# A change to a kernel

A Trainium2 kernel in raw Bass. Each change is traced through the code before it is run; then its result is given, and at the end why.

## The inputs

From the reference program:

~~~python
kernel_name = 'mk_prb_d1_jaxref_r4_9d34b8'
_drawn_inputs = setup_inputs
def setup_inputs(seed: int=0):
    np.random.seed(seed)
    _w = jnp.asarray
    def _L0_attn_setup():
        import jax, jax.numpy as jnp
        import numpy as np
        B, L, C, H, W = (4, 1024, 256, 16, 128)
        D = C // H
        STRIDE = W // 2
        def _local_attention(x, w_qkv, b_qkv, w_out, b_out):
            b, l, c = x.shape
            pad = -l % W
            x = jnp.pad(x, ((0, 0), (0, pad), (0, 0)))
            lp = l + pad
            qkv = (x @ w_qkv + b_qkv).reshape(b, lp, 3, H, D).transpose(2, 0, 3, 1, 4)
            q, k, v = (qkv[0], qkv[1], qkv[2])
            nw = (lp - W) // STRIDE + 1
            idx = jnp.arange(nw)[:, None] * STRIDE + jnp.arange(W)[None, :]
            qw = q[:, :, idx, :]
            kw = k[:, :, idx, :]
            vw = v[:, :, idx, :]
            scores = jnp.einsum('bhnqd,bhnkd->bhnqk', qw, kw) / jnp.sqrt(jnp.float32(D))
            probs = jax.nn.softmax(scores, axis=-1)
            ow = jnp.einsum('bhnqk,bhnkd->bhnqd', probs, vw)
            o = ow.transpose(0, 2, 3, 1, 4).reshape(b, nw * W, c)
            o = o @ w_out + b_out
            return o[:, :l, :]
        key = jax.random.key(seed)
        k0, k1, k2 = jax.random.split(key, 3)
        s = 0.02
        return {'x': jax.random.normal(k0, (B, L, C), jnp.float32), 'w_qkv': jax.random.normal(k1, (C, 3 * C), jnp.float32) * s, 'b_qkv': jnp.zeros((3 * C,), jnp.float32), 'w_out': jax.random.normal(k2, (C, C), jnp.float32) * s, 'b_out': jnp.zeros((C,), jnp.float32)}
    _L0_attn_in = _L0_attn_setup()
    def _L0_ffn_setup():
        import jax, jax.numpy as jnp
        import numpy as np
        TOP_K = 2
        key = jax.random.key(seed)
        k1, k2, k3, k4 = jax.random.split(key, 4)
        B, T, D, H, E = (2, 512, 256, 512, 8)
        x = jax.random.normal(k1, (B, T, D), dtype=jnp.float32)
        w12 = jax.random.normal(k2, (E, 2 * H, D), dtype=jnp.float32) * D ** (-0.5)
        w3 = jax.random.normal(k3, (E, D, H), dtype=jnp.float32) * H ** (-0.5)
        gate_w = jax.random.normal(k4, (E, D), dtype=jnp.float32) * D ** (-0.5)
        return {'x': x, 'w12': w12, 'w3': w3, 'gate_w': gate_w}
    _L0_ffn_in = _L0_ffn_setup()
    _d = {'L0_attn_x': _L0_attn_in['x'], 'L0_attn_w_qkv': _L0_attn_in['w_qkv'], 'L0_attn_b_qkv': _L0_attn_in['b_qkv'], 'L0_attn_w_out': _L0_attn_in['w_out'], 'L0_attn_b_out': _L0_attn_in['b_out'], 'L0_ffn_w12': _L0_ffn_in['w12'], 'L0_ffn_w3': _L0_ffn_in['w3'], 'L0_ffn_gate_w': _L0_ffn_in['gate_w']}
    _x0 = _d['L0_attn_x']
    _d['L0_attn_x'] = jax.random.normal(jax.random.fold_in(jax.random.key(seed), 1), (8, 512, 256), dtype=_x0.dtype)
    del _x0
    return _d
def setup_inputs(seed=0):
    import zlib
    import numpy as np
    out = dict(_drawn_inputs(seed))
    spreads = {'L0_attn_b_qkv': (0.0, 0.285), 'L0_attn_b_out': (0.0, 0.1)}
    factors = {'L0_attn_w_qkv': 7.014}
    for name, (base, spread) in spreads.items():
        noise = np.random.default_rng([zlib.crc32(name.encode()), seed]).standard_normal(out[name].shape)
        drawn = base * np.exp(spread * noise) if base else spread * noise
        out[name] = jnp.asarray(drawn.astype(out[name].dtype))
    for name, factor in factors.items():
        out[name] = (out[name] * factor).astype(out[name].dtype)
    return out
~~~

## The kernel

This version passes the check below. Parts that the changes do not touch are left out, as marked.

~~~python
# ... lines 1 to 4 stand in the diff
BF16 = mybir.dt.bfloat16
F32R = mybir.dt.float32r
I32 = mybir.dt.int32
U32 = mybir.dt.uint32
ALU = mybir.AluOpType
ACT = mybir.ActivationFunctionType
AX_X = mybir.AxisListType.X
P = 128
B, L, D = 8, 512, 256
NC_D = D // P
TB = L // P
NT = B * TB
H, HD = 16, 16
WIN, STRIDE = 128, 64
NWIN = L // WIN
SPAN = STRIDE * (NWIN - 1) + WIN
HH = H // 2
UNITS = 2 * NWIN
HQ = HH // 2
SCALE = float(HD) ** -0.5
E, FH = 8, 512
FC = FH // P
SLOT_TILES = (2 * B * L + E * (P - 1)) // P
XS_TILES = SLOT_TILES + 1
# ... lines 29 to 34 stand in the diff
EPS = 1e-5
BANK = 512
FAR = -3.0e38
ROUND = 1.5 * 2.0 ** 23
Q_LEVELS = (0, 0, 1, 0, 2, 1)
# ... lines 40 to 45 stand in the diff
class Count:
    def __init__(self, start=0, per=0):
        self.base, self.n, self.per = start, 0, per
    def add(self, k=1):
        self.n += k
        return self.base + self.n
    def now(self, less=0):
        return self.base + (self.n - less)
@contextmanager
def loop(eng, times, *counts):
    starts = [c.now() for c in counts]
    with eng.Fori(0, times) as i:
        for c, s in zip(counts, starts):
            c.base, c.n = i * c.per + s, 0
        yield i
        for c in counts:
            assert c.n == c.per, (c.n, c.per)
    for c, s in zip(counts, starts):
        c.base, c.n = s + times * c.per, 0
# ... lines 65 to 67 left out
def layer(nc, x, wqkv, bqk, bv, wout, bout, gate, wexp, out):
    with ExitStack() as ctx:
# ... lines 70 to 74 left out
        def sem(name):
            return ctx.enter_context(nc.semaphore(name))
        xn_dram = nc.dram_tensor("xn_scratch", (B * L, D), F32, kind="Internal").ap()
        ys_dram = nc.dram_tensor("ys_scratch", (DUMP_ROW + SLOT_TILES * P, D), F32, kind="Internal").ap()
        pd_dram = nc.dram_tensor("parts_scratch", (B, NPART, 2, H, HD, SPAN), BF16, kind="Internal").ap()
        xt_dram = nc.dram_tensor("xt_scratch", (B, P, NC_D, SPAN), F32, kind="Internal").ap()
        rows_dram = nc.dram_tensor("rows_scratch", (EXTRA * L, D), F32, kind="Internal").ap()
        WS = shared("WS", [P, 2, 2, 2, NC_D, FH], F32R)
        XN = sb("XN", [P, NT, D])
        WALL = sb("WALL", [P, E * WE])
        QS = sb("QS", [STK, 2, H, SPAN], BF16)
        KS = sb("KS", [STK, 2, H, SPAN], BF16)
        XTS = shared("XTS", [P, 2, 2, NC_D, P], F32R)
        WORK = sb("WORK", [P, 4928])
# ... lines 89 to 105 left out
        EJ = sb("EJ", [1, XS_TILES], I32)
        nq = 4 * SPAN // 2
        PARTS = WORK[:, 0:NPART * nq].bitcast(BF16).rearrange("p (l k t) -> p l k t", l=NPART, k=4)
        at = NPART * nq
# ... lines 110 to 115 left out
        at = 0
# ... lines 117 to 125 left out
        at = NPART * nq + 3 * SPAN + 2 * BANK
        HID = work(2 * FH).rearrange("p (b n) -> p b n", b=2)
        YS = (OSB[:].rearrange("p h d -> p (h d)"), OTS[:].rearrange("p c n -> p (c n)"))
        at = 0
        def temp(n, dt=F32):
            nonlocal at
            at += n
# ... lines 133 to 139 stand in the diff
        BEFORE = temp(P)
        ONES = temp(P)
        STAT = temp(NT * 6).rearrange("p (t s) -> p t s", s=6)
        MEAN, VAR, DIF, STD, RS, TMP = (temp(NT) for _ in range(6))
# ... lines 144 to 151 stand in the diff
        NTL, INCT, BASE = (temp(E) for _ in range(3))
        ONE8 = temp(E)
# ... lines 154 to 161 stand in the diff
        n = E + NT + XS_TILES
        LANE = CF[:, n:n + P]
        KTI = CF[:, n + P:n + P + KT]
        LANE_OWN = CF[:, n + P + KT:n + P + KT + 1]
# ... lines 166 to 176 stand in the diff
        PS = ctx.enter_context(nc.psum_tensor("PS", [P, 8 * BANK], F32))
        def bank(k, n=1):
            return PS[:, k * BANK:(k + n) * BANK]
        S_BANKS = bank(0, 2)
        ST_BANK = (bank(2), bank(3))
        O_BANK, T_BANK, W_BANK, R_BANK = bank(4), bank(5), bank(6), bank(7)
        TOK_BANK = (bank(5), bank(6))
        FIRST_BANK = (bank(2), bank(3), bank(4), bank(7))
        FIRST_STEP = NT // 4
# ... lines 186 to 192 stand in the diff
        consts_made = sem("consts_made")
        var_ready = sem("var_ready")
# ... lines 195 to 201 stand in the diff
        xt_out = sem("xt_out")
        xnt_in = sem("xnt_in")
        bv_ready, bv_full = sem("bv_ready"), sem("bv_full")
# ... lines 205 to 211 left out
        tiles_ready = sem("tiles_ready")
        places_made, tags_made = sem("places_made"), sem("tags_made")
        map_full, map_taken, map_done = sem("map_full"), sem("map_taken"), sem("map_done")
        t_full, t_free = sem("t_full"), sem("t_free")
        w_full, w_free = sem("w_full"), sem("w_free")
        s_full, s_free = sem("s_full"), sem("s_free")
        mh_ready = sem("mh_ready")
        st_full, probs_ready = sem("st_full"), sem("probs_ready")
        o_full, o_free = sem("o_full"), sem("o_free")
        r_full, r_free = sem("r_full"), sem("r_free")
# ... lines 222 to 228 stand in the diff
        xs_in = [sem("xs_in0"), sem("xs_in1")]
        xt_full, xt_high, xt_free = sem("xt_full"), sem("xt_high"), sem("xt_free")
# ... lines 231 to 238 left out
        rest_in = [sem("rest_in0"), sem("rest_in1")]
        extra_in = [sem("extra_in0"), sem("extra_in1")]
# ... lines 241 to 245 left out
        def pair_counts():
            return dict(T=Count(0, 2 * (UNITS + NWIN)), W=Count(0, 2 * 8), S=Count(0, 2 * UNITS),
                        ST=Count(0, 4 * UNITS), O=Count(0, 2 * NWIN), R=Count(0, 2 * NWIN),
                        NB=Count(0, 2), QK=Count(0, 8))
        CONSTS = 22
        PAIR_STEPS = 2 * (UNITS + NWIN + 4 + 3 * NWIN)
        def weights_of(eng, j, half):
            at = eng.value_load(EJ[0:1, bass.ds(j, 1)], min_val=0, max_val=E - 1) * WE
            return WALL[:, bass.ds(at, 2 * NC_D * FH)].rearrange("p (c h n) -> p c h n", c=NC_D, h=2)[:, :, half, :]
        def low_part(eng, j, k, half):
            weights = weights_of(eng, j, half)
            eng.wait_ge(high_ready[half], j + 1)
            eng.tensor_tensor(out=WS[:, 1 - k, half, 1], in0=weights, in1=WS[:, 1 - k, half, 0].bitcast(F32),
                              op=ALU.subtract).then_inc(low_ready[half], 1)
        @block.sync
        def _(sp):
            xv = x.rearrange("(t p) d -> p t d", p=P)
            for g in range(4):
                sp.dma_start(XN[:, 8 * g:8 * g + 8, :], xv[:, 8 * g:8 * g + 8, :]).then_inc(x_in[g], 16)
            nv = xn_dram.rearrange("(t p) d -> p t d", p=P)
            for g in range(4):
# ... lines 267 to 292 stand in the diff
                    sp.wait_ge(w_full, b * 8)
                sp.dma_start(XNT, xt_dram[bass.ds(b + 1, 1)].rearrange("o p c t -> (o p) c t")).then_inc(xnt_in, 16)
            sp.wait_ge(xt_out, 16 * (B - 1))
            load_tokens(0, True)
# ... lines 297 to 311 stand in the diff
                sp.dma_start(ov[:, t, :], XN[:, t, :]).then_inc(out_done, 16)
            for b in range(EXTRA):
                begin(b, b % 2)
                load_tokens(b + 1)
                sp.wait_ge(r_free, (b + 1) * NWIN + 1)
# ... lines 317 to 338 stand in the diff
                sp.dma_start(ov[:, k * TB:(k + 1) * TB, :], XR[:, k * TB:(k + 1) * TB, :]).then_inc(out_done, 16)
            send(LAST)
            sp.wait_ge(out_done, 16 * B)
        @block.gpsimd
        def _(pool):
# ... lines 344 to 381 left out
            def link(ins):
                ins.then_inc(pool_step, 1)
                pool.wait_ge(pool_step, step.add())
# ... lines 385 to 395 left out
            link(pool.tensor_scalar(out=TILE, in0=slots, scalar1=1.0 / P, scalar2=-(P - 1) / (2.0 * P),
                                    op0=ALU.mult, op1=ALU.add))
            link(pool.tensor_scalar(out=TILE, in0=TILE, scalar1=ROUND, scalar2=None, op0=ALU.add, op1=ALU.bypass))
            link(pool.tensor_scalar(out=TILE, in0=TILE, scalar1=-ROUND, scalar2=None, op0=ALU.add, op1=ALU.bypass))
            pool.sem_inc(tiles_ready, 1)
            link(pool.tensor_scalar(out=TMPS, in0=TILE, scalar1=-float(P), scalar2=None, op0=ALU.mult, op1=ALU.bypass))
# ... lines 402 to 412 stand in the diff
            def scatter(j):
                pool.indirect_dma_start(ys_dram, bass.IndirectOffsetOnAxis(SIDX[:, j:j + 1], 0),
                                        YS[j % 2], None).then_inc(y_out[j % 2], 16)
            pool.wait_ge(map_done, 1)
            pool.wait_ge(parts_out, (EXTRA + 1) * PARTS_OUT)
# ... lines 418 to 429 left out
            pool.sem_inc(y_stored, 1)
        @block.scalar
        def _(act):
            c = pair_counts()
            act.dma_start(GW, gate).then_inc(gate_in, 16)
# ... lines 435 to 439 left out
            act.sem_inc(probs_ready, 2)
            act.sem_inc(ht_free, 1)
# ... lines 442 to 444 left out
            def take_part(blk, bk, full, n):
                if blk == 0:
                    wait_some(act, parts_out, c["NB"].now() * PARTS_OUT)
                    c["NB"].add()
# ... lines 449 to 473 stand in the diff
            def exps(u, q):
                act.wait_ge(st_full, c["ST"].add())
                act.activation(PT[:, 2 * (u % 2) + q, :], ST_BANK[q], ACT.Exp, scale=SCALE).then_inc(probs_ready, 1)
            def take_turned():
# ... lines 478 to 489 stand in the diff
                        exps(u, 1)
                    if not (last and u == UNITS - 1):
# ... lines 492 to 498 stand in the diff
                        exps(u + 1, 0)
# ... lines 500 to 510 stand in the diff
                take_turned()
                if not last:
                    exps(0, 1)
            exps(0, 0)
            exps(0, 1)
            for stage in range(2):
                if stage == 0:
# ... lines 518 to 527 stand in the diff
                    weights = weights_of(act, j, half)
                    if used is not None:
                        act.wait_ge((h1_full, h2_full)[half], used)
# ... lines 531 to 537 stand in the diff
                act.wait_ge(probs_ready, c["ST"].now() + 2)
                def take_tanh(j, k):
                    act.wait_ge(h1_full, j + 1)
                    act.activation(HID[:, k, :], bank(2 * k), ACT.Tanh, scale=0.5).then_inc(tanh_ready, 1)
                def take_ht(j):
                    act.wait_ge(ht_full, j + 1)
                    act.activation(HTS, bank(6).rearrange("p (c n) -> p c n", c=FC), ACT.Copy).then_inc(ht_free, 1)
# ... lines 545 to 548 left out
                def take_y(j, k, stored):
                    act.wait_ge(y_full, j + 1)
                    wait_some(act, y_out[k], 16 * stored)
                    act.activation(YS[k], bank(7)[:, 0:D], ACT.Copy).then_inc(ys_ready, 1)
                take_xt(0, 0)
                take_xt(1, 1)
                act.wait_ge(rows_out, 16 * EXTRA)
# ... lines 556 to 575 left out
                act.wait_ge(high_ready[1], XS_TILES)
                act.sem_inc(phase_done, 1)
                act.wait_ge(phase_done, 3)
        @block.vector
        def _(dve):
            c = pair_counts()
            step = Count(0, 0)
            def link(ins):
                ins.then_inc(dve_step, 1)
                dve.wait_ge(dve_step, step.add())
            def tt(o, a, b, op):
                return dve.tensor_tensor(out=o, in0=a, in1=b, op=op)
            def ts(o, a, s1, s2, op0, op1):
                return dve.tensor_scalar(out=o, in0=a, scalar1=s1, scalar2=s2, op0=op0, op1=op1)
            def red(o, a, op, **kw):
                return dve.tensor_reduce(out=o, in_=a, axis=AX_X, op=op, **kw)
            def wide(v, n=E):
                return v.unsqueeze(2).to_broadcast([P, v.shape[1], n])
            for s in (o_free, r_free, w_free, ys_ready):
                dve.sem_inc(s, 1)
            dve.sem_inc(g_done, 2)
            dve.sem_inc(hid_done, 2)
            dve.sem_inc(xt_free, 2)
            def variance(g):
                lo, hi = 8 * g, 8 * g + 8
                dve.wait_ge(x_in[g], 16)
                for t in range(lo, hi):
                    dve.bn_stats(out=STAT[:, t, :], in_=XN[:, t, :]).then_inc(dve_step, 1)
                    step.add()
                dve.wait_ge(dve_step, step.now())
# ... lines 606 to 608 left out
                tt(tmp, ve, vo, ALU.add).then_inc(dve_step, 1)
                step.add()
                tt(mean, me, mo, ALU.add).then_inc(dve_step, 1)
                step.add()
                link(tt(dif, me, mo, ALU.subtract))
                ts(mean, mean, 0.5, None, ALU.mult, ALU.bypass).then_inc(dve_step, 1)
# ... lines 615 to 618 left out
                dve.sem_inc(var_ready, 1)
# ... lines 620 to 636 left out
            dve.wait_ge(consts_made, CONSTS)
            link(dve.tensor_copy(REV, CF[:, 0:E]))
# ... lines 639 to 648 stand in the diff
                if first:
                    link(rest)
                else:
                    rest.then_inc(w_free, 1)
                    dve.wait_ge(w_free, c["W"].now() + 1)
                link(dve.tensor_copy(PARTS[:, 1, blk, :], REST))
                tt(PARTS[:, 2, blk, :], REST, PARTS[:, 1, blk, :], ALU.subtract).then_inc(parts_ready, 1)
            def take_values(n):
                dve.wait_ge(w_full, c["W"].add())
                dve.tensor_copy(VW[:, n, :, 0:HD], W_BANK[:, 0:D].rearrange("p (h d) -> p h d", d=HD)
                                ).then_inc(w_free, 1)
            def route(half):
                ts_ = slice(half * HALF, (half + 1) * HALF)
                def top(scores, most, one_hot):
                    link(red(most, scores, ALU.max))
                    link(tt(EQ[:, ts_, :], scores, wide(most), ALU.is_equal))
                    link(tt(KEY[:, ts_, :], EQ[:, ts_, :], REV.unsqueeze(1).to_broadcast([P, HALF, E]), ALU.mult))
# ... lines 666 to 680 stand in the diff
            for n in range(0, NWIN, 2):
                dve.tensor_copy(VW[:, n:n + 2, :, 0:HD], TOK_BANK[n // 2].rearrange("p (n h d) -> p n h d", n=2, d=HD)
# ... lines 683 to 691 left out
            dve.sem_inc(ranks_taken, 1)
            dve.sem_inc(early_done, 1)
# ... lines 694 to 700 left out
            def take_max():
                wait_some(dve, mh_ready, c["S"].now())
                dve.wait_ge(s_full, c["S"].add())
                red(MNEG[:], S_BANKS.rearrange("p (h k) -> p h k", k=WIN), ALU.max, negate=True).then_inc(s_free, 1)
                dve.wait_ge(s_free, c["S"].now())
                link(dve.tensor_copy(MH[:, 0:HH], MNEG[:]))
                tt(MH[:, HH:2 * HH], MNEG[:], MH[:, 0:HH], ALU.subtract).then_inc(mh_ready, 1)
            def take_negm(k):
                dve.wait_ge(t_full, c["T"].add())
# ... lines 710 to 719 left out
            dve.sem_inc(bases_ready, 1)
# ... lines 721 to 724 left out
            dve.sem_inc(temps_done, 1)
            def norm():
                dve.wait_ge(o_free, c["O"].now() + 1)
# ... lines 728 to 740 left out
            def project(rest, b, n):
                if rest is not None:
# ... lines 743 to 746 left out
                    tt(row(b * TB + n), R_BANK[:, 0:D], total, ALU.add).then_inc(r_free, 1)
                else:
                    dve.wait_ge(r_full, c["R"].add())
                    tt(row(b * TB + n), R_BANK[:, 0:D], BOUT[:], ALU.add).then_inc(r_free, 1)
            def extra(t):
                dve.wait_ge(extra_in[t // TB], 64)
                total = XR[:, t, :]
                link(tt(total, total, XN[:, t, :], ALU.add))
# ... lines 755 to 767 stand in the diff
                dve.sem_inc(map_taken, 1)
                hi, lo = MAP[:, 0, :], MAP[:, 1, :]
                link(dve.scalar_tensor_tensor(out=MA, in0=hi, scalar=float(P), in1=lo, op0=ALU.mult, op1=ALU.add))
                link(ts(MB, hi, 0.0, float(P), ALU.is_gt, ALU.mult))
# ... lines 772 to 778 left out
                dve.sem_inc(map_done, 1)
            def batch(b, par, first=None, rest=None, last=False):
                for u in range(UNITS):
                    if u % 2 == 1 and u > 1:
                        c["T"].add(1)
                    if rest is not None and u == 2:
                        dve.wait_ge(y_stored, 1)
                    if not (last and u == UNITS - 1):
                        take_negm((u + 1) % 2)
                    if not last:
                        if u < 4:
                            split(u)
                        elif u < 6:
                            take_values(u - 4)
                    if u in (2, 4, 6):
                        norm()
                    if u == 6 and not last:
# ... lines 796 to 803 stand in the diff
                        dve.wait_ge(xn_out, 64)
                        if rest is not None:
                            dve.wait_ge(rest_in[par], rest)
                    if u % 2 == 1 and u > 1:
                        project(rest, b, u // 2 - 1)
                    if last:
                        extra(u)
                norm()
                if not last:
                    take_values(3)
                c["T"].add(1)
                project(rest, b, NWIN - 1)
            for stage in range(2):
# ... lines 817 to 829 left out
                dve.wait_ge(r_free, c["R"].now() + 1)
                def hidden(j, k):
                    dve.wait_ge(tanh_ready, j + 1)
                    dve.scalar_tensor_tensor(out=HID[:, k, :], in0=HID[:, k, :], scalar=1.0, in1=bank(2 * k),
                                             op0=ALU.add, op1=ALU.mult).then_inc(g_done, 1)
                    dve.wait_ge(g_done, j + 3)
                    dve.wait_ge(h2_full, j + 1)
                    tt(HID[:, k, :], HID[:, k, :], bank(2 * k + 1), ALU.mult).then_inc(hid_done, 1)
# ... lines 838 to 854 left out
                dve.wait_ge(low_ready[1], XS_TILES)
                dve.sem_inc(phase_done, 1)
                dve.wait_ge(phase_done, 3)
        @block.tensor
        def _(pe):
            c = pair_counts()
            def mm(o, a, b, start=True, stop=True):
                return pe.matmul(o, a, b, start=start, stop=stop)
# ... lines 863 to 872 left out
            def turn_pair(i):
# ... lines 874 to 876 left out
                for ch in range(NC_D):
                    for k in range(2):
                        last = pe.transpose(TOK_BANK[i % 2][:, (2 * ch + k) * P:(2 * ch + k + 1) * P],
                                            XN[:, 2 * i + k, ch * P:(ch + 1) * P], IDF[:])
                last.then_inc(tok_full, 1)
            def score_pair(i):
# ... lines 883 to 907 stand in the diff
                pe.wait_ge(w_free, c["W"].now() + 1)
                project_block(W_BANK[:, 0:SPAN], blk, XNT, w_full)
                c["W"].add()
            def values(n):
                pe.wait_ge(w_free, c["W"].now() + 1)
# ... lines 913 to 917 left out
            mm(bank(0)[:, NT * E:2 * NT * E], ONES, MASK.rearrange("p t e -> p (t e)")).then_inc(ranks_full, 1)
            def scores(par, u):
                n, half = u // 2, u % 2
                wait_some(pe, s_free, c["S"].now())
# ... lines 922 to 927 left out
            def shift_row():
                pe.wait_ge(mh_ready, c["S"].now())
                wait_some(pe, t_free, c["T"].now())
                pe.transpose(T_BANK[0:STK, 0:P // 2].bitcast(BF16), MH[:], IDB[:]).then_inc(t_full, 1)
                c["T"].add()
            def shifted(par, u):
                n, half = u // 2, u % 2
                w = slice(n * STRIDE, n * STRIDE + WIN)
                pe.wait_ge(t_free, c["T"].now())
                for q in range(2):
                    pe.wait_ge(probs_ready, c["ST"].now() + 1)
# ... lines 939 to 945 left out
            def weighted(u, behind):
                n, half = u // 2, u % 2
                if half == 0:
                    pe.wait_ge(o_free, c["O"].now() + 1)
                pe.wait_ge(probs_ready, c["ST"].now() + 2 - behind)
# ... lines 951 to 957 left out
            def turn():
                pe.wait_ge(o_free, c["O"].now() + 1)
                pe.wait_ge(t_free, c["T"].now())
# ... lines 961 to 965 left out
            def project(tfree):
                pe.wait_ge(t_free, tfree)
                pe.wait_ge(r_free, c["R"].now() + 1)
                for ch in range(NC_D):
# ... lines 970 to 976 stand in the diff
            shift_row()
            scores(0, 1)
            shifted(0, 0)
# ... lines 980 to 990 stand in the diff
                for u in range(UNITS):
                    if u % 2 == 1 and u > 1:
                        turn()
                    if not last:
# ... lines 995 to 1001 stand in the diff
                        weighted(u - 1, 2)
                    if not (last and u == UNITS - 1):
                        shift_row()
                    if 1 < u < UNITS - 1:
                        weighted(u - 1, 2)
# ... lines 1007 to 1020 stand in the diff
                    if u % 2 == 1 and u > 1:
                        project(c["T"].now(0 if last and u == UNITS - 1 else 1))
                weighted(UNITS - 1, 0)
                if not last:
                    shifted(1 - par, 0)
                turn()
                project(c["T"].now())
            for stage in range(2):
# ... lines 1029 to 1040 left out
                pe.wait_ge(r_full, c["R"].now())
                pe.wait_ge(o_free, c["O"].now() + 1)
                pe.wait_ge(t_free, c["T"].now())
# ... lines 1044 to 1050 stand in the diff
                    pe.wait_ge(xt_free, j + 1)
                    for ch in range(NC_D):
                        last = pe.transpose(bank(4 + k)[:, ch * P:(ch + 1) * P], XS[:, k, ch * P:(ch + 1) * P], IDF[:])
                    last.then_inc(xt_full, 1)
                def up(j, k, half):
# ... lines 1056 to 1058 left out
                    pe.wait_ge(low_ready[half], j + 1)
# ... lines 1060 to 1086 left out
                pe.wait_ge(r_free, c["R"].now() + 1)
                with pe.Fori(0, SLOT_TILES // 2) as i:
                    for k in range(2):
                        j = 2 * i + k
                        up(j + 1, 1 - k, 0)
                        at = expert(j)
# ... lines 1093 to 1100 left out
                pe.sem_inc(phase_done, 1)
                pe.wait_ge(phase_done, 3)
# ... lines 1103 to 1131 left out
~~~

## The check

Each version is built for the chip and then run in the instruction-level simulator with its race detector on. The run must end, and the outputs must be finite and agree with the reference within bounds. A version can fail by a data race, a semaphore race, a deadlock, NaN or inf, wrong values, a read of memory that it has not written, or a refusal by the build. The simulator fills memory that was never written with NaN and refuses most reads of bytes that still belong to an earlier tile.

## Change 1, to the kernel above

~~~diff
--- before.py
+++ after.py
@@ -1,4 +1,5 @@
 from contextlib import ExitStack, contextmanager
+from functools import partial
 import concourse.bass as bass
 from concourse import mybir
 F32 = mybir.dt.float32
@@ -29,6 +30,8 @@
 KT = 2 * NT
 DUMP_ROW = 2 * B * L
 EARLY = 4
+LATE = 6
+PLACES_POOL = 48
 LAST = B - 1
 EXTRA = 2
 WE = NC_D * 2 * FH + FC * D
@@ -40,6 +43,8 @@
 K_LEVELS = (0, 1, 0, 2, 0, 1)
 NLEV = len(Q_LEVELS)
 STK = NLEV * HD
+BLOCKS = (0, 2, 1, 3)
+CHUNKS = 4
 NPART = 3
 PARTS_OUT = 4 * NPART * 16
 MID_PAIRS = (B - 4) // 2
@@ -133,7 +138,8 @@
             assert at <= E * WE
             v = WALL[:, at - n:at]
             return v if dt == F32 else v.bitcast(dt)
-        XT = temp(NC_D * NT * P).rearrange("p (c n) -> p c n", c=NC_D)
+        at = EARLY * WE
+        XT = temp(NC_D * 3 * L).rearrange("p (c n) -> p c n", c=NC_D)
         GW = temp(NC_D * E).rearrange("p (c e) -> p c e", c=NC_D)
         BV = temp(NC_D)
         BVB = temp(NC_D * P).rearrange("p (c n) -> p c n", c=NC_D)
@@ -144,8 +150,10 @@
         G, EQ, KEY, G2, MASK = (temp(NT * E).rearrange("p (t e) -> p t e", e=E) for _ in range(5))
         REV = temp(E)
         KM = temp(NT)
-        assert at <= EARLY * WE
-        at = EARLY * WE
+        NINT = 3 + NT + XS_TILES + P + KT + 1 + XS_TILES
+        INTS = temp(E + NINT, I32)
+        assert at <= LATE * WE
+        at = LATE * WE
         OH1, OH2, RANK, SLOT, PICK = (temp(NT * E).rearrange("p (t e) -> p t e", e=E) for _ in range(5))
         TOT, INC, EXC, RMASK = (temp(NT * E) for _ in range(4))
         M1, M2, E2, PA = (temp(NT) for _ in range(4))
@@ -154,8 +162,6 @@
         CMP = temp(E * NT).rearrange("p (e t) -> p e t", e=E)
         CMPJ = temp(XS_TILES * E).rearrange("p (j e) -> p j e", e=E)
         EJF = temp(XS_TILES)
-        NINT = 3 + NT + XS_TILES + P + KT + 1 + XS_TILES
-        INTS = temp(E + NINT, I32)
         CF = temp(E + NINT)
         TH = CF[:, E:E + NT]
         JI = CF[:, E + NT:E + NT + XS_TILES]
@@ -166,11 +172,17 @@
         DUMP = CF[:, n + P + KT + 1:n + P + KT + 1 + XS_TILES]
         SLOTF = temp(KT).rearrange("p (k t) -> p k t", k=2)
         TILE, IN_TILE, TMPS = (temp(KT) for _ in range(3))
-        HIT = temp(KT * XS_TILES // 2, BF16).rearrange("p (s j) -> p s j", j=XS_TILES)
-        TAG = temp(KT * XS_TILES, BF16).rearrange("p (s v j) -> p s v j", v=2, j=XS_TILES)
+        HIT = CMPJ.rearrange("p j e -> p (j e)").bitcast(BF16).rearrange("p (s j) -> p s j", j=XS_TILES)
+        flat = XN[:].rearrange("p t d -> p (t d)")
+        TAG = flat[:, 4 * D:22 * D].bitcast(BF16).rearrange("p (s v j) -> p s v j", v=2, j=XS_TILES)
+        PLACE_A = flat[:, 22 * D:32 * D].bitcast(BF16).rearrange("p (s m) -> p s m", m=P)
+        PLACE_B = temp((KT - 40) * P // 2, BF16).rearrange("p (s m) -> p s m", m=P)
         MAP = temp(2 * XS_TILES).rearrange("p (v j) -> p v j", v=2)
         MA, MB = temp(XS_TILES), temp(XS_TILES)
-        PLACE = XN[:, 8:24, :].rearrange("p t d -> p (t d)").bitcast(BF16).rearrange("p (s m) -> p s m", m=P)
+        def place(s):
+            return PLACE_A[:, s, :] if s < 40 else PLACE_B[:, s - 40, :]
+        def xt_at(t):
+            return ((0 if t < TB else 1 + (t // TB - 1) % 2) * TB + t % TB) * P
         assert 2 * NT * D + NT * D == E * WE
         YG = WALL[:, 0:2 * NT * D].rearrange("p (t k d) -> p t k d", k=2, d=D)
         XR = WALL[:, 2 * NT * D:].rearrange("p (t d) -> p t d", d=D)
@@ -186,7 +198,7 @@
         BV_BANK = bank(1)[:, NT * E:NT * E + D]
         HALF = NT // 2
         MAP_BANK = bank(7)[:, D:D + 2 * XS_TILES]
-        QUARTER = KT // 4
+        PIECE = KT // 8
         x_in = [sem(f"x_in{g}") for g in range(4)]
         gate_in = sem("gate_in")
         consts_in = sem("consts_in")
@@ -195,7 +207,6 @@
         std_ready = sem("std_ready")
         xn_ready = sem("xn_ready")
         tok_full, tok_free = sem("tok_full"), sem("tok_free")
-        gates_full = sem("gates_full")
         first_full = sem("first_full")
         values_taken = sem("values_taken")
         temps_done = sem("temps_done")
@@ -222,7 +233,8 @@
         part0_ready = sem("part0_ready")
         parts_ready = sem("parts_ready")
         parts_out = sem("parts_out")
-        stack_in = [sem("stack_in0"), sem("stack_in1")]
+        stack_in = [[sem(f"stack_in{par}_{half}") for half in range(2)] for par in range(2)]
+        scored = sem("scored")
         weights_in = sem("weights_in")
         phase_done = sem("phase_done")
         y_stored = sem("y_stored")
@@ -267,26 +279,28 @@
                 sp.wait_ge(xn_ready, 8 * g + 8)
                 sp.dma_start(nv[:, 8 * g:8 * g + 8, :], XN[:, 8 * g:8 * g + 8, :]).then_inc(xn_out, 16)
             def stacks(nb, par, at_once=False):
-                def of(l, k):
-                    return pd_dram[bass.ds(nb, 1), l, k].rearrange("o h d t -> (o h d) t")
-                def out_(k):
-                    for blk in (2 * k, 2 * k + 1):
-                        sp.wait_ge(parts_ready, nb * 4 + (blk + 1))
+                def of(l, k, half):
+                    return pd_dram[bass.ds(nb, 1), l, k, half * HH:(half + 1) * HH].rearrange("o h d t -> (o h d) t")
+                def out_(half):
+                    for i in range(2):
+                        blk = BLOCKS[2 * half + i]
+                        sp.wait_ge(parts_ready, nb * 4 + (2 * half + i + 1))
                         for l in range(NPART):
-                            sp.dma_start(of(l, k)[(blk % 2) * P:(blk % 2 + 1) * P], PARTS[:, l, blk, :]
-                                         ).then_inc(parts_out, 16)
-                def back(k, stack, levels):
-                    sp.wait_ge(parts_out, nb * PARTS_OUT + (2 if at_once else k + 1) * (PARTS_OUT // 2))
-                    for l in range(NLEV):
-                        sp.dma_start(stack[HD * l:HD * l + HD, par],
-                                     of(levels[l], k).rearrange("(h d) t -> d h t", d=HD)).then_inc(stack_in[par], 16)
+                            sp.dma_start(of(l, blk // 2, half), PARTS[:, l, blk, :]).then_inc(parts_out, 16)
+                def back(half):
+                    sp.wait_ge(parts_out, nb * PARTS_OUT + (2 if at_once else half + 1) * (PARTS_OUT // 2))
+                    for k, stack, levels in ((0, QS, Q_LEVELS), (1, KS, K_LEVELS)):
+                        for l in range(NLEV):
+                            sp.dma_start(stack[HD * l:HD * l + HD, par, half * HH:(half + 1) * HH],
+                                         of(levels[l], k, half).rearrange("(h d) t -> d h t", d=HD)
+                                         ).then_inc(stack_in[par][half], 16)
                 out_(0)
                 if at_once:
                     out_(1)
-                back(0, QS, Q_LEVELS)
+                back(0)
                 if not at_once:
                     out_(1)
-                back(1, KS, K_LEVELS)
+                back(1)
             stacks(0, 0, at_once=True)
             def load_tokens(b, first=False):
                 if not first:
@@ -297,15 +311,9 @@
             sp.wait_ge(first_full, 4 + NWIN)
             rv = rows_dram.rearrange("(t p) d -> p t d", p=P)
             ov = out.rearrange("(t p) d -> p t d", p=P)
-            yv = ys_dram[0:DUMP_ROW].rearrange("(k t p) d -> p t k d", k=2, p=P)
             def begin(b, par):
                 sp.wait_ge(r_free, b * NWIN + 1)
                 stacks(b + 1, 1 - par)
-            def rest(b, done):
-                t = bass.ds(b * TB, TB)
-                sp.dma_start(XR[:, t, :], xv[:, t, :]).then_inc(done, 16)
-                for k in range(2):
-                    sp.dma_start(YG[:, t, k, :], yv[:, t, k, :]).then_inc(done, 16)
             def send(b):
                 sp.wait_ge(r_free, b * NWIN + (NWIN + 1))
                 t = bass.ds(b * TB, TB)
@@ -317,22 +325,14 @@
                 t = slice(b * TB, (b + 1) * TB)
                 sp.dma_start(rv[:, t, :], XN[:, t, :]).then_inc(rows_out, 16)
             sp.wait_ge(rows_out, 16 * EXTRA)
-            sp.wait_ge(y_stored, 1)
-            sp.wait_ge(phase_done, 3)
-            rest(EXTRA, rest_in[0])
             with sp.Fori(0, MID_PAIRS) as i:
                 for par in range(2):
                     b = 2 * i + (EXTRA + par)
                     begin(b, par)
                     load_tokens(b + 1)
-                    rest(b + 1, rest_in[1 - par])
                     send(b)
             b = LAST - 1
             begin(b, 0)
-            rest(b + 1, rest_in[1])
-            for k in range(EXTRA):
-                sp.dma_start(XN[:, k * TB:(k + 1) * TB, :], rv[:, k * TB:(k + 1) * TB, :]).then_inc(extra_in[k], 16)
-                rest(k, extra_in[k])
             send(b)
             for k in range(EXTRA):
                 sp.wait_ge(extra_ready, (k + 1) * TB)
@@ -402,11 +402,10 @@
             link(pool.tensor_tensor(out=IN_TILE, in0=slots, in1=TMPS, op=ALU.add))
             pool.wait_ge(xn_out, 64)
             pool.wait_ge(tok_full, NT // 2)
-            for q in range(4):
-                for i in range(q * QUARTER, (q + 1) * QUARTER):
-                    last = pool.tensor_scalar(out=PLACE[:, i, :], in0=LANE, scalar1=IN_TILE[:, i:i + 1], scalar2=None,
-                                              op0=ALU.is_equal, op1=ALU.bypass)
-                last.then_inc(places_made, 1)
+            pool.sem_inc(tiles_ready, 1)
+            for i in range(PLACES_POOL):
+                pool.tensor_scalar(out=place(i), in0=LANE, scalar1=IN_TILE[:, i:i + 1], scalar2=None,
+                                   op0=ALU.is_equal, op1=ALU.bypass).then_inc(places_made, 1)
             def gather(j):
                 pool.indirect_dma_start(XS[:, j % 2, :], None, xn_dram,
                                         bass.IndirectOffsetOnAxis(GIDX[:, j:j + 1], 0)).then_inc(xs_in[j % 2], 16)
@@ -449,25 +448,37 @@
                 act.wait_ge(full, n)
                 act.activation(PARTS[:, 0, blk, :], bk[:, 0:SPAN], ACT.Identity,
                                bias=BQK[:, blk:blk + 1]).then_inc(part0_ready, 1)
+            def load_expert(e):
+                n = WE // CHUNKS
+                for c in range(CHUNKS):
+                    w = slice(e * WE + c * n, e * WE + (c + 1) * n)
+                    act.dma_start(WALL[:, w], wexp[:, w]).then_inc(weights_in, 16)
             take_sqrt(0)
             take_sqrt(1)
             for i in range(NT // 2):
+                if 2 <= i < 2 + EARLY:
+                    act.wait_ge(x_in[3], 16)
+                    load_expert(i - 2)
                 act.wait_ge(tok_full, i + 1)
-                act.activation(XT[:, :, 2 * i * P:2 * (i + 1) * P],
+                if i >= 6 and i % 2 == 0:
+                    act.wait_ge(scored, i - 2)
+                    act.wait_ge(xt_out, 16 * (i // 2 - 2))
+                at = xt_at(2 * i)
+                act.activation(XT[:, :, at:at + 2 * P],
                                TOK_BANK[i % 2].rearrange("p (c n) -> p c n", c=NC_D), ACT.Copy).then_inc(tok_free, 1)
                 if i in (3, 7):
                     take_sqrt((i + 1) // 4 + 1)
                 if i == FIRST_STEP:
                     act.wait_ge(consts_in, 80)
-                    for blk in range(4):
-                        take_part(blk, FIRST_BANK[blk], first_full, blk + 1)
+                    for n, blk in enumerate(BLOCKS):
+                        take_part(blk, FIRST_BANK[blk], first_full, n + 1)
                 if i % 2 == 0 and i:
                     src = i // 2 - 1
                     act.wait_ge(tok_free, i)
                     if src:
-                        act.dma_start(xt_dram[src], XT[:, :, src * L:src * L + SPAN]).then_inc(xt_out, 16)
+                        act.dma_start(xt_dram[src], XT[:, :, xt_at(src * TB):xt_at(src * TB) + SPAN]).then_inc(xt_out, 16)
             act.wait_ge(tok_free, NT // 2)
-            act.dma_start(xt_dram[B - 1], XT[:, :, (B - 1) * L:(B - 1) * L + SPAN]).then_inc(xt_out, 16)
+            act.dma_start(xt_dram[B - 1], XT[:, :, xt_at((B - 1) * TB):xt_at((B - 1) * TB) + SPAN]).then_inc(xt_out, 16)
             act.wait_ge(gap_ready, 2)
             act.activation(E2, PA, ACT.Exp).then_inc(e2_ready, 1)
             c["T"].add(1)
@@ -478,12 +489,20 @@
                 act.wait_ge(t_full, c["T"].add())
                 act.activation(OTS[:], T_BANK[:, 0:D].rearrange("p (c n) -> p c n", c=NC_D), ACT.Copy
                                ).then_inc(t_free, 1)
-            def load_expert(e):
-                act.dma_start(WALL[:, e * WE:(e + 1) * WE], wexp[:, e * WE:(e + 1) * WE]).then_inc(weights_in, 16)
-            def batch(first=None, after=None, last=False):
+            xv = x.rearrange("(t p) d -> p t d", p=P)
+            rv = rows_dram.rearrange("(t p) d -> p t d", p=P)
+            yv = ys_dram[0:DUMP_ROW].rearrange("(k t p) d -> p t k d", k=2, p=P)
+            def rest(b, done):
+                t = bass.ds(b * TB, TB)
+                act.dma_start(XR[:, t, :], xv[:, t, :]).then_inc(done, 16)
+                for k in range(2):
+                    act.dma_start(YG[:, t, k, :], yv[:, t, k, :]).then_inc(done, 16)
+            def rows_back(b):
+                t = slice(b * TB, (b + 1) * TB)
+                act.dma_start(XN[:, t, :], rv[:, t, :]).then_inc(extra_in[b], 16)
+                rest(b, extra_in[b])
+            def batch(first=None, last=False):
                 for u in range(UNITS):
-                    if after and u == 3:
-                        act.wait_ge(y_stored, 1)
                     if u % 2 == 1 and u > 1:
                         take_turned()
                     if u > 0:
@@ -492,7 +511,7 @@
                         c["T"].add(1)
                     if not last:
                         if u < 4:
-                            take_part(u, W_BANK, w_full, c["W"].add())
+                            take_part(BLOCKS[u], W_BANK, w_full, c["W"].add())
                         else:
                             c["W"].add(1)
                     if u < UNITS - 1:
@@ -500,11 +519,11 @@
                     if first == 0 and u == 0:
                         act.wait_ge(early_done, 1)
                         act.wait_ge(xt_out, 16 * (B - 1))
-                        for e in range(EARLY):
+                        for e in range(EARLY, LATE):
                             load_expert(e)
                     if first == 1 and u == 4:
                         act.wait_ge(map_done, 1)
-                        for e in range(EARLY, E):
+                        for e in range(LATE, E):
                             load_expert(e)
                 if not last:
                     exps(0, 0)
@@ -518,10 +537,16 @@
                     for b in range(EXTRA):
                         batch(first=b)
                 else:
-                    with loop(act, MID_PAIRS, c["T"], c["W"], c["ST"], c["NB"]):
+                    act.wait_ge(y_stored, 1)
+                    rest(EXTRA, rest_in[0])
+                    with loop(act, MID_PAIRS, c["T"], c["W"], c["ST"], c["NB"]) as i:
                         for par in range(2):
-                            batch(after=True)
+                            rest(2 * i + (EXTRA + 1 + par), rest_in[1 - par])
+                            batch()
+                    rest(LAST, rest_in[1])
+                    rows_back(0)
                     batch()
+                    rows_back(1)
                     batch(last=True)
                     break
                 def high_part(j, k, half, used=None):
@@ -531,7 +556,7 @@
                     act.activation(WS[:, 1 - k, half, 0], weights, ACT.Copy
                                    ).then_inc(high_ready[half], 1)
                 act.wait_ge(temps_done, 1)
-                act.wait_ge(weights_in, 16 * E)
+                act.wait_ge(weights_in, 16 * E * CHUNKS)
                 act.wait_ge(map_done, 1)
                 high_part(0, 0, 0)
                 high_part(0, 0, 1)
@@ -639,10 +664,11 @@
             dve.wait_ge(consts_in, 80)
             for k in range(NC_D):
                 dve.tensor_copy(BVB[:, k, :], BV[:, k:k + 1].to_broadcast([P, P])).then_inc(bv_ready, 1)
-            def split(blk, first=False):
+            def split(n, first=False):
+                blk = BLOCKS[n]
                 wait_some(dve, parts_ready, c["QK"].now())
                 dve.wait_ge(part0_ready, c["QK"].add())
-                dve.wait_ge(*((first_full, blk + 1) if first else (w_full, c["W"].add())))
+                dve.wait_ge(*((first_full, n + 1) if first else (w_full, c["W"].add())))
                 bk = FIRST_BANK[blk] if first else W_BANK
                 rest = dve.scalar_tensor_tensor(out=REST, in0=bk[:, 0:SPAN], scalar=BQK[:, blk:blk + 1],
                                                 in1=PARTS[:, 0, blk, :], op0=ALU.add, op1=ALU.subtract)
@@ -666,15 +692,15 @@
                     link(red(KM[:, ts_], KEY[:, ts_, :], ALU.max))
                     link(tt(one_hot, KEY[:, ts_, :], wide(KM[:, ts_]), ALU.is_equal))
                 g, g2, oh1, oh2 = (v[:, ts_, :] for v in (G, G2, OH1, OH2))
-                dve.wait_ge(gates_full, half + 1)
+                dve.wait_ge(scored, (half + 1) * HALF // 2)
                 link(dve.tensor_copy(g, bank(half)[:, 0:HALF * E].rearrange("p (t e) -> p t e", e=E)))
                 top(g, M1[:, ts_], oh1)
                 link(dve.scalar_tensor_tensor(out=g2, in0=oh1, scalar=FAR, in1=g, op0=ALU.mult, op1=ALU.add))
                 top(g2, M2[:, ts_], oh2)
                 tt(MASK[:, ts_, :], oh1, oh2, ALU.add).then_inc(mask_ready, 1)
                 tt(PA[:, ts_], M2[:, ts_], M1[:, ts_], ALU.subtract).then_inc(gap_ready, 1)
-            for blk in range(4):
-                split(blk, True)
+            for n in range(4):
+                split(n, True)
             route(0)
             route(1)
             dve.wait_ge(first_full, 4 + NWIN)
@@ -755,13 +781,17 @@
                 weigh(t)
                 dve.sem_inc(extra_ready, 1)
             def tags(q):
-                s = slice(q * QUARTER, (q + 1) * QUARTER)
-                if q == 0:
-                    dve.wait_ge(tiles_ready, 1)
-                link(tt(HIT[:, s, :], JI.unsqueeze(1).to_broadcast([P, QUARTER, XS_TILES]), wide(TILE[:, s], XS_TILES),
+                s = slice(q * PIECE, (q + 1) * PIECE)
+                hit = HIT[:, (q % 2) * PIECE:(q % 2 + 1) * PIECE, :]
+                link(tt(hit, JI.unsqueeze(1).to_broadcast([P, PIECE, XS_TILES]), wide(TILE[:, s], XS_TILES),
                         ALU.is_equal))
-                tt(TAG[:, s, 0, :], HIT[:, s, :], wide(KTI[:, s], XS_TILES), ALU.mult).then_inc(tags_made, 1)
-                ts(TAG[:, s, 1, :], HIT[:, s, :], LANE_OWN, None, ALU.mult, ALU.bypass).then_inc(tags_made, 1)
+                tt(TAG[:, s, 0, :], hit, wide(KTI[:, s], XS_TILES), ALU.mult).then_inc(tags_made, 1)
+                ts(TAG[:, s, 1, :], hit, LANE_OWN, None, ALU.mult, ALU.bypass).then_inc(tags_made, 1)
+                if q:
+                    dve.wait_ge(tags_made, 2 * q)
+            def places():
+                tt(PLACE_B[:, PLACES_POOL - 40:, :], LANE.unsqueeze(1).to_broadcast([P, KT - PLACES_POOL, P]),
+                   wide(IN_TILE[:, PLACES_POOL:], P), ALU.is_equal).then_inc(places_made, KT - PLACES_POOL)
             def take_map():
                 dve.wait_ge(map_full, 1)
                 link(dve.tensor_copy(MAP.rearrange("p v j -> p (v j)"), MAP_BANK))
@@ -796,8 +826,13 @@
                         take_values(2)
                     if not (last and u >= UNITS - 2):
                         take_max()
-                    if first == 0 and u >= UNITS - 4:
-                        tags(u - (UNITS - 4))
+                    if first == 0 and u >= 3:
+                        if u == 3:
+                            dve.wait_ge(tiles_ready, 2)
+                        tags(u - 3)
+                    if first == 1 and u < 2:
+                        tags(5 + u)
+                        (places if u == 0 else partial(tags, 7))()
                     if first == 1 and u == 2:
                         take_map()
                     if u == 3:
@@ -883,25 +918,23 @@
                 pe.wait_ge(tok_free, i + 1)
                 for t in (2 * i, 2 * i + 1):
                     for ch in range(NC_D):
-                        last = mm(bank(t // HALF)[:, (t % HALF) * E:(t % HALF + 1) * E], XT[:, ch, t * P:(t + 1) * P], GW[:, ch, :],
+                        last = mm(bank(t // HALF)[:, (t % HALF) * E:(t % HALF + 1) * E], XT[:, ch, xt_at(t):xt_at(t) + P], GW[:, ch, :],
                                   ch == 0, ch == NC_D - 1)
-                return last
+                last.then_inc(scored, 1)
             turn_pair(0)
             pe.wait_ge(gate_in, 16)
             for i in range(1, NT // 2):
                 turn_pair(i)
-                last = score_pair(i - 1)
-                if i == HALF // 2:
-                    last.then_inc(gates_full, 1)
+                score_pair(i - 1)
                 if i == FIRST_STEP:
                     pe.wait_ge(consts_in, 80)
-                    for blk in range(4):
+                    for blk in BLOCKS:
                         project_block(FIRST_BANK[blk][:, 0:SPAN], blk, XT, first_full)
             pe.wait_ge(bv_ready, NC_D)
             for ch in range(NC_D):
                 last = mm(BV_BANK, BVB[:, ch, :], WOUT[:, ch, :], ch == 0, ch == NC_D - 1)
             last.then_inc(bv_full, 1)
-            score_pair(NT // 2 - 1).then_inc(gates_full, 1)
+            score_pair(NT // 2 - 1)
             for n in range(NWIN):
                 project_values(TOK_BANK[n // 2][:, (n % 2) * D:(n % 2 + 1) * D], n, XT, first_full)
             def queries_keys(blk):
@@ -970,7 +1003,8 @@
                     last = mm(R_BANK[:, 0:D], OTS[:, ch, :], WOUT[:, ch, :], ch == 0, ch == NC_D - 1)
                 last.then_inc(r_full, 1)
                 c["R"].add()
-            pe.wait_ge(stack_in[0], 2 * NLEV * 16)
+            for half in range(2):
+                pe.wait_ge(stack_in[0][half], 2 * NLEV * 16)
             pe.wait_ge(ranks_taken, 1)
             pe.wait_ge(values_taken, NWIN // 2)
             scores(0, 0)
@@ -980,11 +1014,11 @@
             loads = Count(2 * NLEV * 16, 2 * NLEV * 16)
             def slot_map():
                 pe.wait_ge(r_free, c["R"].now() + 1)
-                for q in range(4):
-                    pe.wait_ge(places_made, q + 1)
+                pe.wait_ge(places_made, KT)
+                for q in range(8):
                     pe.wait_ge(tags_made, 2 * q + 2)
-                    for s in range(q * QUARTER, (q + 1) * QUARTER):
-                        last = mm(MAP_BANK, PLACE[:, s, :], TAG[:, s, :, :].rearrange("p v j -> p (v j)"),
+                    for s in range(q * PIECE, (q + 1) * PIECE):
+                        last = mm(MAP_BANK, place(s), TAG[:, s, :, :].rearrange("p v j -> p (v j)"),
                                   s == 0, s == KT - 1)
                 last.then_inc(map_full, 1)
             def batch(b, par, first=None, last=False):
@@ -995,7 +1029,7 @@
                         if u == 0:
                             pe.wait_ge(xnt_in, b * 16 + 16)
                         if u < 4:
-                            queries_keys(u)
+                            queries_keys(BLOCKS[u])
                         else:
                             values(u - 4)
                     if u in (1, UNITS - 1):
@@ -1007,14 +1041,13 @@
                     if u < UNITS - 2:
                         scores(par, u + 2)
                     elif not last:
-                        if u == UNITS - 2:
-                            if par == 1:
-                                loads.add(2 * NLEV * 16)
-                            pe.wait_ge(stack_in[1 - par], loads.now())
+                        if u == UNITS - 2 and par == 1:
+                            loads.add(2 * NLEV * 16)
+                        pe.wait_ge(stack_in[1 - par][u - (UNITS - 2)], loads.now())
                         scores(1 - par, u + 2 - UNITS)
                     if u < UNITS - 1:
                         shifted(par, u + 1)
-                    if first == 1 and u == 1:
+                    if first == 1 and u == 2:
                         slot_map()
                     if first == 1 and u == 3:
                         pe.wait_ge(map_taken, 1)
@@ -1044,7 +1077,7 @@
                 pe.wait_ge(w_free, c["W"].now() + 1)
                 pe.wait_ge(s_free, c["S"].now())
                 pe.wait_ge(probs_ready, c["ST"].now() + 2)
-                pe.wait_ge(weights_in, 16 * E)
+                pe.wait_ge(weights_in, 16 * E * CHUNKS)
                 pe.wait_ge(temps_done, 1)
                 def tokens(j, k):
                     pe.wait_ge(xs_in[k], (j - k) * 8 + 16)
~~~

### Trace

1. The diff, hunk by hunk:
   - Constants: `LATE`, `PLACES_POOL=48`, `BLOCKS=(0,2,1,3)`, `CHUNKS=4`.
   - Temps in `WALL`: the early group starts at `EARLY*WE`, `XT` shrinks to three batches, `INTS` moves to the early group, and the late group starts at `LATE*WE`.
   - `HIT` overlays `CMPJ`, `TAG` and `PLACE_A` go into `XN`, and `PLACE_B` is a temp.
   - Semaphores: `gates_full` is replaced by `scored`; `stack_in` is split by half.
   - SP: stacks are sent per head half; `rest` and the row reload leave SP, with the `y_stored` and `phase_done` waits.
   - Pool: 48 places, one increment each, and a second `tiles_ready`.
   - ACT: experts in four chunks, 0 to 3 in the prologue; `XT` rotates; ACT issues `rest` and `rows_back`.
   - DVE: eight tag pieces, 16 places, block order.
   - PE: `scored`, split stack waits, `slot_map` at u=2.

2. Space. `WE` = 2048+1024 = 3072, so the early group has 6144 columns.
   - Early: 3072 (`XT`) +16+2+256+128+128+192+192+1280+8+32+380 = 5686 columns. The 458 spare columns are 1832 bytes per partition, and the assert holds.
   - Late: 1280+1024+128+24+8+256+576+72+380+64+192+1536+144+144 = 5828 of 6144, 1264 bytes spare.
   - Views: `HIT` has 576*2 = 1152 = 16*72 bf16. `TAG` has 18*256*2 = 9216 = 64*2*72. `PLACE_A` has 2560*2 = 40*128. All rearranges divide.

3. Does rotating `XT` overwrite live data? `xt_at` gives batch 0 slot 0, odd batches slot 1 and even ones slot 2.
   - At i=6 ACT writes batch 3 over batch 1 (pairs 2 and 3). It first waits `scored` 4, pairs 0 to 3, and `xt_out` 16. The store of batch 1 was issued at i=4.
   - At i=8 the waits are 6 and 32, and only stores 1 and 2 have been issued, so no later store can fill the count.
   - At i=14 the waits are 12 and 80 = stores 1 to 5. Odd i is covered by the preceding even one.
   - PE reaches `score_pair(3)` after `turn_pair(4)`, which needs only early copies, so no cycle forms. Batch 0 stays for `project_block` and the values.

4. Do the prologue loads hit anything? Experts 0 to 3 write columns 0 to 12288, where no printed temp lies any more. Experts 4 and 5 wait `early_done` and all of `xt_out`; that region holds what the old early region held, plus `INTS`. The readers of `INTS` are mostly unprinted; constants are taken through `CF`, after `consts_made`. Each expert gives 4*16, and both totals are `16 * E * CHUNKS`.

5. Routing. `dve.wait_ge(scored, (half + 1) * HALF // 2)` is 8, then 16. Eight pairs are exactly the sixteen tiles in bank 0; pair 8 starts bank 1. The missing `gates_full` loses nothing.

6. Block order. PE projects 0,2,1,3 with `first_full` rising 1 to 4; ACT and DVE take `n + 1` in that order. Steady state uses `BLOCKS[u]` on PE and ACT and `split(u)` on DVE. Block 0 stays first, so `if blk == 0` still guards `PARTS`. On SP half 0 sends blocks 0 and 2, both with `blk % 2` = 0, at `of(l, blk // 2, 0)`, 128 rows. `back(0)` waits 96 of 192 before `out_(1)` is issued, so the count is exact.

7. Stack waits. Each half gets 2*6*16 = 192. Unit 0 needs half 0 and unit 1 half 1; PE waits `stack_in[1 - par][0]` at u=6 and `[1]` at u=7. `loads` is 192 for batch 0 and 384 at batch 1, added once at u=6 and reused at u=7.

8. `TAG` in `XN` tiles 4 to 21: do the first writes collide with readers of `XN`? DVE waits `tiles_ready` 2 at batch 0, u=3. Pool gives the second increment after `xn_out` 64, `tok_full` 16 and the linked `IN_TILE`. Batch 0 writes only rows 0 to 3. Batch 1 writes row 4 at u=3, after DVE's `take_map` at u=2 waited `map_full`, which the last map matmul increments. Row 4 is therefore free.

9. `HIT` double buffer. Pieces 0 to 4 run at batch 0 u=3..7, then 5 and 6 at batch 1 u=0,1, with 7 after 6. The end of `tags(q)` waits `2*q`, that is, pieces up to q-1 complete; `tags(q+1)` overwrites the half of q-1. For q=2 the wait at the end of `tags(1)` is 2, piece 0 complete. Each TAG read of `hit` follows a link. `CMPJ`'s own uses are not printed, but `EJ` is due before the batches.

10. `places()` writes 16*128 into `PLACE_B[:, 8:, :]`; operand shapes are [P,16,128]. Pool gives 48 and DVE 16, and PE waits the full 64, so no partial mixture meets the wait. The DVE instruction increments by 16. The Trainium skill's quick reference lists compute semaphores as incrementing by 1; whether a larger step on an engine instruction is refused is not shown, and no other printed compute instruction uses one. This stays open as a build risk.

11. Can `slot_map` at u=2 hang? PE arrives after `scores(par, 4)` and `shifted(par, 3)`. DVE's tags 5 to 7 and the places come at u=0 and u=1 after `take_max`, needing nothing later from PE. DVE's u=2 `take_max` precedes `take_map`, and its scores were issued ahead of `slot_map`. `map_taken` is awaited at u=3 ahead of `project`, so bank 7 is not written while the map is read.

12. SP without `phase_done`. After `rows_out` it enters `begin(2)`: `r_free` 9 may be met before the expert phase. Does it then write early? `out_(0)` of batch 3 waits `parts_ready` 13, and 12 exist until DVE's stage 1 split, which follows DVE's wait on `phase_done` 3. The later SP transfers stand behind that.

13. `rest` on ACT. It follows ACT's own `phase_done` 3 and `y_stored`, so `WALL` is no longer weights and `ys_dram` is written. `rest_in[0]` gets batches 2, 4, 6 and `rest_in[1]` 3, 5, 7, each 48. `rest(4)` is issued when ACT starts batch 3, after scores that need DVE past u=3 of batch 2. Tiles are distinct. The removed `y_stored` wait at u=3 is replaced by the earlier one, protecting `OTS`.

14. `rows_back(0)` comes after ACT's batch 5; ACT waited `rows_out` 32 in stage 0. `extra_in[k]` gets 16+48 = 64, as awaited. Stage 1 rows are tiles 8 and up. `loop` yields i, used with ACT registers; `partial` is imported; the loop variable `c` in `load_expert` is local to it.

15. Weighing. The riskiest new access is `TAG` over `XN` row 4, closed by DVE's `dve.wait_ge(map_full, 1)` before the row write; the rotating `XT` is closed by `scored` and `xt_out`. What remains is the 16-step compute increment and the unprinted readers of `INTS` and `CMPJ`. No certain fault was found, so the forecast is that the version passes.

Verdict before the run: it passes the check (chance of passing: 77 in 100).

### Result

The version passed the check. It also gave the right result on a Trainium2 chip.

## Why change 1 passed

A near version failed with a data race:

~~~text
RaceCondition: Single-core race (core 0)
READ(KS) without proper synchronization with prior op WRITE(KS) that updates stack_in1_1 to 112, but this READ only waited on stack_in1_1 >= 0. The prior op is SDMA packets on HWDGE queue of SP (qSPDynamicHW) engines 0,1,2,3,4,5,6,7,8,9,10,11,12,13,14,15 (#75 on engine 0).
Prior Instruction I-146 :  SP DMACopy out=[dt.bfloat16@KS_set+7680:[[10240, 16], [320, 8], [1, 320]]] in=[dt.bfloat16@parts_scratch_set+614400:[[320, 16], [5120, 8], [1, 320]]] queue=qSPDynamicHW mode=Copy oob_is_err=True cce_op=AluOpType.bypass single_packet=False ant_dge_precooked=True  update:S[stack_in1_1]+=16
[cut]
~~~

From that version to this one:

~~~diff
--- before.py
+++ after.py
@@ -1042,8 +1042,7 @@
                         scores(par, u + 2)
                     elif not last:
-                        if u == UNITS - 2:
-                            if par == 1:
-                                loads.add(2 * NLEV * 16)
-                            pe.wait_ge(stack_in[1 - par][u - (UNITS - 2)], loads.now())
+                        if u == UNITS - 2 and par == 1:
+                            loads.add(2 * NLEV * 16)
+                        pe.wait_ge(stack_in[1 - par][u - (UNITS - 2)], loads.now())
                         scores(1 - par, u + 2 - UNITS)
                     if u < UNITS - 1:
~~~

The place most easily broken is the hand-over to the next batch's stacks. The change splits one count per parity into `stack_in[par][half]`, 2*6*16 = 192 per half and batch. PE reads the next stacks early: at u=6 `scores(1 - par, 0)` reads heads of half 0, at u=7 `scores(1 - par, 1)` reads half 1. Because `pe.wait_ge(stack_in[1 - par][u - (UNITS - 2)], loads.now())` stands outside the `u == UNITS - 2` test, it runs in both trips, on half 0 and then half 1, while `loads.add` still runs once per odd batch.

The near version kept that wait under the test, so index 1 was never awaited there. Its message fits: KS offset 7680 is parity 1 (5120) plus half 1 (2560), and 112 = 7*16 is the seventh load, the first KS one after six QS. The READ had waited only for `stack_in1_1 >= 0`. The reading instruction is cut; likely it is `scores(1, 1)` in batch 0 at u=7.

In the kernel before the change, one wait on `stack_in[1 - par]` covered both halves. The deciding rule comes from the message, and the Trainium skill's page on DMA agrees: only the completed semaphore count shows that the data has landed. The near version on a chip: not run.

The trace in hindsight. The forecast was right. Step 7 decided it: "Unit 0 needs half 0 and unit 1 half 1; PE waits `stack_in[1 - par][0]` at u=6 and `[1]` at u=7", with `loads` 192 and then 384. Step 15 ranked `TAG` over row 4 as the riskiest access instead, although the near version's run shows the split wait was the tight place.

The space sums, 5686 and 5828 of 6144, recount correctly.

The pass settles step 10's doubt: the increment by 16 on a DVE instruction builds and runs, on the chip too. Steps 4 and 9 left the readers of `INTS` and the other uses of `CMPJ` to lines that are not printed; no fault showed there.

To carry over. When one DMA completion semaphore is split into one per half, check that every consumer of each half is ordered behind that half's full count, by its own wait or through an engine that has waited, before its first read of that half after each load, and that a wait indexed by the trip is not still nested under a test for one trip only.
